# A change to a kernel

A Trainium2 kernel in raw Bass. Each change is traced through the code before it is run; then its result is given, and at the end why.

## The inputs

From the reference program:

~~~python
kernel_name = 'mk_prb_d2_jaxref_r8_40acb0'
~~~

The reference program's inputs, by name, type and shape:

~~~text
L0_attn_x: float32 [4, 512, 128]
L0_attn_W_disp: float32 [128, 256]
L0_attn_W_val: float32 [128, 128]
L0_attn_rel_pos_emb: float32 [64, 16]
L0_attn_W_strain: float32 [16, 16]
L0_attn_W_pos: float32 [16, 16]
L0_attn_W_bond: float32 [16, 1]
L0_attn_W_dmg: float32 [16, 16]
L0_attn_b_dmg: float32 [16]
L0_attn_W_dmg_out: float32 [16, 1]
L0_attn_b_dmg_out: float32 [1]
L0_attn_W_cproj: float32 [128, 128]
L0_ffn_scale: float32 [128]
L0_ffn_gate_w: float32 [16, 128]
L0_ffn_gate_b: float32 [16]
L0_ffn_mlp1_w: float32 [16, 256, 128]
L0_ffn_mlp1_b: float32 [16, 256]
L0_ffn_mlp2_w: float32 [16, 128, 128]
L0_ffn_mlp2_b: float32 [16, 128]
L1_attn_w_qkv: float32 [128, 384]
L1_attn_w_out: float32 [128, 128]
L1_ffn_rw1: float32 [128, 512]
L1_ffn_rb1: float32 [512]
L1_ffn_rw2: float32 [512, 8]
L1_ffn_rb2: float32 [8]
L1_ffn_W1: float32 [8, 128, 512]
L1_ffn_b1: float32 [8, 512]
L1_ffn_W2: float32 [8, 512, 128]
L1_ffn_b2: float32 [8, 128]
~~~

## The kernel

This version passes the check below. Parts that the changes do not touch are left out, as marked.

~~~python
from contextlib import ExitStack
import concourse.bass as bass
from concourse import mybir
F32 = mybir.dt.float32
F32R = mybir.dt.float32r
I32 = mybir.dt.int32
U32 = mybir.dt.uint32
BF16 = mybir.dt.bfloat16
ALU = mybir.AluOpType
ACT = mybir.ActivationFunctionType
AX = mybir.AxisListType
P = 128
B, T, C = 4, 512, 128
NT = T // P
TT = B * NT
H0, BD, HS = 16, 16, 8
WIN = 64
G = 2
HG = H0 // G
PAD = WIN - 1
TP = PAD + T + 1
JQ = WIN // 4
NG = 8
ORDER = (1, 0, 2, 3)
E0, K0, I0 = 16, 4, 128
LIMIT, ALPHA = 7.0, 1.702
H1, HD = 16, 8
HQ = 4
# ... lines 29 to 33 left out
ROWS = 4 * GROUPS * P
# ... lines 35 to 38 left out
RING = 4
WIDE = 3
BLK = 32
SPAN = BLK + WIN - 1
# ... lines 43 to 55 stand in the diff
SCALE1 = float(C) ** -0.5
# ... lines 57 to 63 left out
def chain_of(engine, count):
    def link(instruction):
        engine.wait_ge(count.sem, count.inc(instruction))
# ... lines 67 to 81 stand in the diff
    ctx = ExitStack()
    with ctx:
        def sb(name, shape, dt=F32, where=ctx):
            return where.enter_context(nc.sbuf_tensor(name, shape, dt))
# ... lines 86 to 89 left out
        ident = sb("ident", [P, P])
# ... lines 91 to 136 left out
def first_layer(nc, t_in, l0, sb, psum, sem, ident, ACC, nhalf, stats, mv, rstd, carried):
    x = t_in["L0_attn_x"].rearrange("b t c -> (b t) c").rearrange("(n p) c -> p n c", p=P)
    attT, wcp, route, b2r, d_zero, _ = carried
    xnT = sb("xnT", [P, B, TP], F32, l0)
    rows = sb("rows", [P, TT, XROW], F32, l0)
# ... lines 142 to 151 left out
    goali = sb("goali", [P, NTILE0], U32, l0)
# ... lines 153 to 158 left out
    index = sb("index", [E0, 32], F32, l0)
# ... lines 160 to 162 left out
    wad = sb("wad", [P, G, 2, P], F32, l0)
    PT = sb("PT", [P, WIN], F32, l0)
    lred = sb("lred", [P, 2, 4, 32], F32, l0)
    mz = sb("mz", [P, JQ, WIN], F32, l0)
    bdmg = sb("bdmg", [P, 1], F32, l0)
    bdo = sb("bdo", [P, 1], F32, l0)
    wval = sb("wval", [P, C], F32, l0)
    lones = sb("lones", [P, 4, 32], F32, l0)
# ... lines 171 to 176 stand in the diff
    d_attn_w, d_gate_w, d_mlp_w = sem("d_attn_w"), sem("d_gate_w"), sem("d_mlp_w")
    xs = nc.dram_tensor("xs", [ROWS, C], F32, kind="Internal").ap()
    carried[-1].append(xs)
    band = nc.dram_tensor("band", [NT, P, 32 * P], F32, kind="Internal").ap()
    xs0 = nc.dram_tensor("xs0", [ROWS0, XROW], F32, kind="Internal").ap()
# ... lines 182 to 190 stand in the diff
        tT = sb("tT", [P, B, T], F32, su)
        X = sb("X", [P, TT, C], F32, su)
        XN = sb("XN", [P, TT, C], F32, su)
        w1r = sb("w1r", [P, E0, C], F32, su)
        w2r = sb("w2r", [P, E0, C], F32, su)
        wdisp = sb("wdisp", [P, G, P], F32, su)
        wdispT = sb("wdispT", [P, G, P], F32, su)
        wrep = sb("wrep", [P, 2, BD], F32, su)
        wcol = sb("wcol", [P, 2], F32, su)
        wblk = sb("wblk", [P, 2, HG, BD], F32, su)
        rel = sb("rel", [WIN, BD], F32, su)
# ... lines 202 to 209 left out
        bpart = sb("bpart", [P, 4, P], BF16, su)
        mask8 = sb("mask8", [P, HG], F32, su)
        ones8 = sb("ones8", [P, HG], F32, su)
        mt = sb("mt", [WIN, WIN], F32, su)
        mt2 = sb("mt2", [WIN, JQ, 32, 4], F32, su)
        norms = sb("norms", [P, B, 2, NT], F32, su)
        gsc = sb("gsc", [P, TT, E0], F32, su)
        m8 = sb("m8", [P, TT, 8], F32, su)
        eq = sb("eq", [P, TT, E0], F32, su)
# ... lines 219 to 224 stand in the diff
        xn_ready, tf_ready = sem("xn_ready"), sem("tf_ready")
        xnT_pe, tT_pe, xnT_sb, tT_sb = sem("xnT_pe"), sem("tT_pe"), sem("xnT_sb"), sem("tT_sb")
        exp_ready, exp_done = sem("exp_ready"), sem("exp_done")
        mlp_pe, mlp_sb, mzt_pe, mzt_sb = sem("mlp_pe"), sem("mlp_sb"), sem("mzt_pe"), sem("mzt_sb")
        @block.sync
        def _(sp):
            for b in range(B):
                sp.dma_start(X[:, NT * b:NT * b + NT, :], x[:, NT * b:NT * b + NT, :]).then_inc(d_x[b], 16)
            with nc.allow_non_contiguous_dma(reason="small weights"):
                sp.dma_start(w1r[:], dram_rows(t_in["L0_ffn_mlp1_w"], 0, [[2 * C, I0], [2 * I0 * C, E0], [1, C]])).then_inc(d_mlp_w, 16)
                sp.dma_start(w2r[:], t_in["L0_ffn_mlp2_w"].rearrange("e h i -> h e i")).then_inc(d_mlp_w, 16)
                sp.dma_start(wval[:], t_in["L0_attn_W_val"]).then_inc(d_small, 16)
                for half in range(2):
                    sp.dma_start(wcp[64 * half:64 * half + 64, :, :],
                                 t_in["L0_attn_W_cproj"].rearrange("(g r) n -> r g n", g=G)).then_inc(d_small, 16)
                sp.dma_start(b2r[:], t_in["L0_ffn_mlp2_b"]).then_inc(d_small, 16)
            sp.wait_ge(small_pool, 3)
            zeros = Z[:, ZQ:JQ, :].rearrange("p q t -> p (q t)")
            flat = xs0.rearrange("(p n) c -> p (n c)", p=P)
# ... lines 244 to 249 stand in the diff
            sp.wait_ge(mlp_sb, 8)
            sp.dma_start(w2d.rearrange("e p c -> p e c"), w2T[:]).then_inc(d_small, 16)
        @block.gpsimd
        def _(pool):
            link = chain_of(pool, s_pool)
            link(pool.memset(ident[:], 0.0))
            pool.affine_select(out=ident[:], in_=ident[:], compare_op=ALU.not_equal, fill=1.0, base=0,
                               pattern=[[-1, P]], channel_multiplier=1).then_inc(small_pool, 1)
            link(pool.memset(nhalf[:], -0.5))
            link(pool.memset(ones8[:], 1.0))
            link(pool.affine_select(out=mask8[:], in_=ones8[:], compare_op=ALU.is_ge, fill=0.0, base=0,
# ... lines 261 to 266 stand in the diff
                                    base=-PAD, pattern=[[1, WIN]], channel_multiplier=1))
# ... lines 268 to 280 left out
            pool.tensor_copy(mt2[:], mt[:].rearrange("t (q j) -> t q j", j=4).unsqueeze(2).to_broadcast([WIN, JQ, 32, 4])
                             ).then_inc(small_pool, 1)
# ... lines 283 to 422 left out
        def _(pe):
            def rows(b):
# ... lines 425 to 496 left out
    items_reduced, banks_free = sem("items_reduced"), sem("banks_free")
    strain_ready, gelu_done, th_ready = sem("strain_ready"), sem("gelu_done"), sem("th_ready")
    tok_turned, tok_moved, h_ready, xg_ready, sig_ready, s_ready, y_ready, y_used = (
        sem(n) for n in ("moe_turned", "moe_moved", "h_ready", "xg_ready", "sig_ready", "s_ready", "y_ready", "y_used"))
    d_scatter, d_w2, goals_ready = sem("d_scatter0"), sem("d_w2_"), sem("goals_ready")
    d_xl, d_ys, d_w1 = ([sem(f"{what}_{n}_") for n in range(2)] for what in ("d_xl", "d_ys", "d_w1"))
    d_yg = (d_parts, d_w2)
# ... lines 504 to 507 left out
    d_in = [[sem(f"d_band_in{k}_{half}") for half in range(2)] for k in range(NT)]
    band_pe, band_act, band_dve, vw_pe, vw_sb, nd_pe, rc_ready, att_ready = (
        sem(n) for n in ("band_pe", "band_act", "band_dve", "vw_pe", "vw_sb", "nd_pe", "rc_ready", "att_ready"))
    wide_zero, side_pe, side_sb = sem("wide_zero"), sem("side_pe"), sem("side_sb")
# ... lines 512 to 518 stand in the diff
            a = ACC[:, t, :]
            ins = v.scalar_tensor_tensor(out=a, in0=yg[k % 2][:, t, :], scalar=gates0[:, k, t:t + 1], in1=a, op0=ALU.mult, op1=ALU.add)
        ins.then_inc(added, 1)
    def gate_values(pool):
        link = chain_of(pool, s_pool)
        for k in range(K0):
            link(pool.tensor_tensor(gt, key, top[:, :, k:k + 1].to_broadcast([P, TT, E0]), ALU.subtract))
            link(pool.tensor_scalar(gt, gt, 0.0, 1.0, ALU.is_equal, ALU.mult))
            link(pool.tensor_tensor(gt, gt, route[:], ALU.mult))
            for w in (8, 4, 2):
                link(pool.tensor_tensor(gt[:, :, 0:w], gt[:, :, 0:w], gt[:, :, w:2 * w], ALU.add))
# ... lines 530 to 543 stand in the diff
                since = attT[0:E0, 0, 1, 2 * I0:2 * I0 + 2 * NTILE0].rearrange("p (n t) -> p n t", n=2)
                own = attT[0:E0, 0, 1, 2 * I0 + 2 * NTILE0:2 * I0 + 3 * NTILE0]
            rest = ring[:, RING - 1, 0]
            halves = ring[:, RING - 1, 1].bitcast(BF16)
            third = rest.rearrange("p b t -> p (b t)").bitcast(BF16)[:, 0:B * T].rearrange("p (b t) -> p b t", b=B)
            parts = (halves[:, :, 0:T], halves[:, :, T:2 * T], third)
            LG = psum(f"LG{g}", [P, 2, 2, T], lp)
            SD = psum(f"SD{g}", [P, 2, T], lp)
            PH = psum(f"PH{g}", [P, T], lp)
            PY = psum(f"PY{g}", [P, 4, C], lp)
            block = lp.enter_context(nc.Block())
# ... lines 555 to 561 stand in the diff
                    if n >= 2:
                        sp.wait_ge(tok_turned, n - 1)
                        sp.wait_ge(goals_ready, n - 1)
                    sp.dma_start(xl[:, n % 2], xs0[4 * P * n:4 * P * n + 4 * P, :].rearrange("(n p) c -> p n c", p=P)).then_inc(d_xl[n % 2], 16)
                def weights1(n):
                    if n >= 2:
                        sp.wait_ge(h_ready, n - 1)
                    for a in range(4):
                        e = sp.value_load(owneri[0:1, 4 * n + a:4 * n + a + 1], min_val=0, max_val=E0 - 1)
                        sp.dma_start(w1s[:, n % 2, a, :], w1d[bass.ds(e, 1), :, :].rearrange("o p i -> p (o i)")).then_inc(d_w1[n % 2], 16)
                def weights2(n):
                    if n:
                        sp.wait_ge(y_ready, n)
# ... lines 575 to 586 stand in the diff
                                     zeros.rearrange("p q t -> p (q t)").rearrange("p (g r) -> p g r", g=NG)).then_inc(d_zero, 16)
                    flat = xs.rearrange("(p n) c -> p (n c)", p=P)
                    span = GROUPS * 4 * C // 4
                    for i in range(4):
# ... lines 591 to 619 stand in the diff
                def goals(n):
                    pool.wait_ge(d_xl[n % 2], 16 * (n // 2 + 1))
                    slots, pairs = xl[:, n % 2, :, C:C + K0], xl[:, n % 2, :, C + K0:XROW]
# ... lines 623 to 625 left out
                    link(pool.tensor_tensor(match[:, :, 0:2], match[:, :, 0:2], match[:, :, 2:4], ALU.add))
# ... lines 627 to 649 stand in the diff
                                                    bounds_check=ROWS0 - 1, oob_is_err=True).then_inc(d_scatter, 16)
                goals(groups[0])
                for n in groups:
# ... lines 653 to 668 stand in the diff
                    if it > 7:
                        return
# ... lines 671 to 677 stand in the diff
                    v.wait_ge(th_ready, Q0 + q + 1)
                    t0 = first_step(4 * q)
                    zq = Z[:, q, t0:T]
# ... lines 681 to 723 left out
                def move_out(n):
                    if n is not None:
                        v.wait_ge(y_ready, n + 1)
                        if n >= 2:
                            v.wait_ge(d_ys[n % 2], 64 * (n // 2))
# ... lines 729 to 735 stand in the diff
                    item(5, it)
                    move_out(before)
# ... lines 738 to 747 left out
                    move_out(A)
# ... lines 749 to 770 stand in the diff
                glu_out(moe_groups(g, 7)[1])
                move_out(moe_groups(g, 7)[1])
                logits(1, 15)
            @block.scalar
            def _(act):
                def gelu(n, it):
# ... lines 777 to 779 left out
                        return
# ... lines 781 to 787 stand in the diff
                    f = 2 * pe_item(g, it, n)
                    tiles = ring[:, slot, 0, :, t0:T]
                    act.wait_ge(sd_ready, f + 1)
                    act.activation(ring[:, slot, 1, 0:2, t0:T], SD[:, :, t0:T], ACT.Gelu).then_inc(sd_taken, 1)
                    act.activation(tiles, tiles, ACT.Gelu)
                    act.wait_ge(sd_ready, f + 2)
                    act.activation(ring[:, slot, 1, 2:4, t0:T], SD[:, :, t0:T], ACT.Gelu).then_inc(gelu_done, 1)
# ... lines 795 to 801 stand in the diff
                                   bias=bdo[:, 0:1], scale=0.5).then_inc(th_ready, 1)
                def sig(n):
                    if n is not None:
                        act.wait_ge(xg_ready, n + 1)
                        act.activation(t2[:], xg[:], ACT.Tanh, scale=ALPHA / 2).then_inc(sig_ready, 1)
                def body(it):
# ... lines 808 to 816 left out
                    gelu(8, it)
# ... lines 818 to 826 stand in the diff
                    body(it)
            @block.tensor
            def _(pe):
                def reduce(n, it):
# ... lines 831 to 835 left out
                    slot, par, t0 = n % RING, q % 2, first_step(j)
                    if n % 4 == 0:
                        pe.wait_ge(banks_free, Q0 + q + 1)
                    pe.wait_ge(gelu_done, N0 + j + 1)
                    for s in range(2):
                        for b in range(B):
                            mm = pe.matmul(LG[32 * b:32 * b + 32, par, s, t0:T], lred[:, s, n % 4, :], ring[:, slot, s, b, t0:T],
                                           start=(n % 4 == 0), stop=(n % 4 == 3))
                    mm.then_inc(items_reduced, 1)
# ... lines 845 to 863 stand in the diff
                                      start=True, stop=False)
                    for i in range(2):
                        for q in range(4):
                            mm = pe.matmul(SD[32 * q:32 * q + 32, i, t0:T], eyes[0:96, 4, :], DS[0:96, q, 2 * half + i, PAD + t0:PAD + T],
                                           start=False, stop=True)
                    mm.then_inc(sd_ready, 1)
                def count():
# ... lines 871 to 902 left out
                def expert_out(n):
                    if n is not None:
                        pe.wait_ge(s_ready, n + 1)
                        pe.wait_ge(d_w2, 64 * (n + 1))
                        pe.wait_ge(y_used, n)
                        for a in range(4):
                            mm = pe.matmul(PY[:, a, :], xg[:, P * a:P * a + P], w2s[:, a, :], start=True, stop=True)
                        mm.then_inc(y_ready, 1)
                def body(it):
                    A, B_ = moe_groups(g, it)
# ... lines 913 to 919 stand in the diff
                    strain(5, it, 0)
                    turn(B_)
                    strain(5, it, 1)
# ... lines 923 to 934 left out
                    strain(10, it, 0)
                    strain(10, it, 1)
                if g == 0:
# ... lines 938 to 953 stand in the diff
            rc = Z[:, 0, 0:2 * P].rearrange("p (a t) -> p a t", a=2)
            ZT = psum(f"ZT{g}", [P, JQ, P], sm)
            WB = psum(f"WB{g}", [P, 4, 4, P], sm)
            block = sm.enter_context(nc.Block())
            M0 = NT * g
# ... lines 959 to 962 left out
            def parts_of(k):
                return ((0, HALF), (HALF, NG)) if k == 0 else ((0, NG),)
            def scored(k):
# ... lines 966 to 971 stand in the diff
                if k == 0 and part == 0 or 0 < k < NT - 1:
                    return d_out[k], 16 * (g + 1)
                return d_out[NT - 1], 32 * g + (32 if k else 16)
# ... lines 975 to 979 left out
            def read(engine, k, half, only=None):
                engine.wait_ge(wide_zero, (WIDE + 1) * g + min(k, WIDE - 1) + 1)
                if k >= WIDE:
                    engine.wait_ge(band_pe, 8 * (M0 + k - WIDE + 1))
                for part, (f, l) in enumerate(parts_of(k)):
                    if only not in (None, part):
                        continue
                    engine.wait_ge(*written(k, part))
# ... lines 988 to 1003 stand in the diff
                def write(k):
                    for part, (f, l) in enumerate(parts_of(k)):
# ... lines 1006 to 1011 stand in the diff
# ... lines 1012 to 1015 left out
                if g == G - 1:
                    for k in range(2):
# ... lines 1018 to 1023 stand in the diff
                v.tensor_tensor(zh, zh, mz[:], ALU.add).then_inc(zm_ready, 1)
                def weigh(k):
                    m, par = M0 + k, k % 2
# ... lines 1027 to 1030 left out
                    for f, l in parts_of(k):
                        v.tensor_reduce(mx[:, par, 4 * f:4 * l], zt[:, 4 * f:4 * l], AX.XY, ALU.max).then_inc(mx_ready, 1)
                        v.wait_ge(mx_ready, 5 * g + (k + 1 if k else f // HALF) + 1)
                        v.tensor_tensor(diffs[par][:, 4 * f:4 * l], zt[:, 4 * f:4 * l],
                                        mx[:, par, 4 * f:4 * l].unsqueeze(2).unsqueeze(3).to_broadcast([P, 4 * (l - f), JQ, 4]),
                                        ALU.subtract).then_inc(zs_ready, 1)
                def turn(k):
                    if k == 0:
                        v.wait_ge(ex_ready, 5 * g + 5)
                    for i in range(1, 8, 2):
                        v.wait_ge(band_pe, 8 * (M0 + k) + i + 1)
                        v.tensor_copy(wtT[:, 4 * i:4 * i + 4, :], turned(i)).then_inc(band_dve, 1)
# ... lines 1043 to 1048 left out
                def bias(i):
                    v.wait_ge(side_pe, 2 * i + 2)
                    a = ACC[:, NT * i:NT * i + NT, :]
                    v.tensor_tensor(a, a, WB[:, 2], ALU.add).then_inc(side_sb, 1)
                for k in range(NT):
                    weigh(k)
                if g == G - 1:
                    for k in range(2):
                        add_rows(v, k, 0)
# ... lines 1058 to 1063 stand in the diff
                        bias(k)
# ... lines 1065 to 1069 left out
            def _(act):
                def weigh(k):
                    if k >= 2:
                        for part in range(len(parts_of(k - 2))):
                            act.wait_ge(*written(k - 2, part))
                    for f, l in parts_of(k):
                        act.wait_ge(zs_ready, 5 * g + (k + 1 if k else f // HALF) + 1)
                        act.activation(zs[:, k % 2, f:l].rearrange("p g s n -> p g n s"),
                                       diffs[k % 2].rearrange("p (g n) q j -> p g n (q j)", n=4)[:, f:l], ACT.Exp).then_inc(ex_ready, 1)
# ... lines 1079 to 1085 stand in the diff
                def values(k):
                    m, par = M0 + k, k % 2
# ... lines 1088 to 1094 left out
                def turn(k):
                    if k == 0:
                        act.wait_ge(ex_ready, 5 * g + 5)
                    for i in range(0, 8, 2):
                        act.wait_ge(band_pe, 8 * (M0 + k) + i + 1)
                        act.copy(wtT[:, 4 * i:4 * i + 4, :], turned(i)).then_inc(band_act, 1)
# ... lines 1101 to 1104 left out
                act.wait_ge(wide_zero, (WIDE + 1) * (g + 1))
# ... lines 1106 to 1115 stand in the diff
                    m, ti = M0 + k, ORDER[k]
# ... lines 1117 to 1120 left out
                    for q in range(JQ):
                        mm = pe.transpose(scored(k)[:, q, :], Z[:, q, P * ti:P * ti + P], ident[:])
                    mm.then_inc(zt_ready, 1)
# ... lines 1124 to 1130 stand in the diff
                    for n in range(NT):
                        t = NT * (i // 2) + n
                        if i % 2 == 0:
                            mm = pe.transpose(WB[0:E0, 2, n, :], route[:, t, :], ident[:])
                        else:
                            mm = pe.matmul(WB[:, 2, n, :], rtT[:, n, :], b2r[:], start=True, stop=True)
                    mm.then_inc(side_pe, 1)
# ... lines 1138 to 1145 left out
                def turn(k):
                    m, par = M0 + k, k % WIDE
                    for i in range(8):
                        for part, (f, l) in enumerate(parts_of(k)):
                            if i == f:
                                for half in range(2):
                                    pe.wait_ge(*landed(k, part, half))
                        before = max(4 * m + i // 2 - 1, 0)
# ... lines 1154 to 1160 stand in the diff
                    pe.wait_ge(band_act, 4 * m + 4)
# ... lines 1162 to 1186 left out
                values(0)
# ... lines 1188 to 1201 stand in the diff
    attT, wcp, route, b2r, d_zero, (xs,) = carried
    ys = nc.dram_tensor("ys", [ROWS, C], F32, kind="Internal").ap()
# ... lines 1204 to 1247 left out
    with ExitStack() as su:
# ... lines 1249 to 1252 left out
        S = [psum(f"sv{i}", [P, 512], su) for i in range(8)]
# ... lines 1254 to 1275 left out
        def _(pool):
# ... lines 1277 to 1295 left out
            def rows(lo, hi, dst):
# ... lines 1297 to 1372 left out
    KS = sb("KS", [P, 2, HQ, T], F32R, l1)
    QS = sb("QS", [P, 2, HQ, T], F32R, l1)
# ... lines 1375 to 1386 left out
    yo = sb("yo", [P, 2, 4, C], F32, l1)
# ... lines 1388 to 1437 left out
    for s in range(STAGES):
        for n in range(steps[s]):
            both = len(fronts[s]) > 0 and len(backs[s]) > 0
            for k, tasks in ((0, fronts[s]), (1, backs[s])):
                if n < len(tasks):
                    slot = k if both else n % 2
                    if k == 0 and s == 1 and n % 2 and n < START_STEP - 1:
                        slot = 3
# ... lines 1446 to 1463 left out
    def hi_of(b, name):
        slot = slot_of(b, name)
        return hi[slot if slot < 2 else int(name[1])]
    def pairs_of(b, name):
        slot = slot_of(b, name)
        return SS[:, slot, :, :] if slot < 2 else PHh[:].rearrange("p n a t -> p n (a t)")
    def bank_of(b, name):
        slot = slot_of(b, name)
# ... lines 1472 to 1520 left out
    def _(sp):
# ... lines 1522 to 1525 left out
        def store(n):
            sp.wait_ge(y_out, n + 1)
            sp.dma_start(ys[4 * P * n:4 * P * n + 4 * P, :].rearrange("(n p) c -> p n c", p=P), yo[:, n % 2, :, :]).then_inc(d_yo[n % 2], 16)
# ... lines 1529 to 1543 left out
        for kind, n in pieces:
# ... lines 1545 to 1554 left out
        for half in range(2):
# ... lines 1556 to 1560 left out
    def _(pool):
# ... lines 1562 to 1570 left out
        def ranks():
            pool.wait_ge(gate_ready, 1)
            before, tot = counts[:, 0], counts[:, 1]
# ... lines 1574 to 1609 left out
        def slots(k):
# ... lines 1611 to 1615 left out
        def scatter(k):
            for t in range(TT):
                pool.indirect_dma_start(xs[:, :], bass.IndirectOffsetOnAxis(ap=sloti[:, k, t:t + 1], axis=0), XN[:, t, :], None,
                                        bounds_check=ROWS - 1, oob_is_err=True).then_inc(d_scatter, 16)
# ... lines 1620 to 2123 left out
~~~

## The check

Each version is built for the chip and then run in the instruction-level simulator with its race detector on. The run must end, and the outputs must be finite and agree with the reference within bounds. A version can fail by a data race, a semaphore race, a deadlock, NaN or inf, wrong values, a read of memory that it has not written, or a refusal by the build. The simulator fills memory that was never written with NaN and refuses most reads of bytes that still belong to an earlier tile. The race detector takes semaphore waits and drains, with what follows from them, as order. Queue order serves between TensorE's matmuls and transposes, except in the row-tile case below; on another engine it does not order a compute instruction's write after an earlier compute instruction's read, whatever the distance. It also counts as data races, when nothing orders them, two engines on one PSUM bank and 32-partition quadrant, reads included; two matmuls from different row tiles of one tiling mode into one bank and quadrant; and two Pool instructions in which different Q7 cores both read or both write the same 16 partitions, the cores being counted from each operand's start partition. A wait on an engine's compute instruction covers its earlier compute instructions. Most reads of SBUF or PSUM bytes last written under another tensor's name are refused, padding included.

## Change 1, to the kernel above

~~~diff
--- before.py
+++ after.py
@@ -43,13 +43,13 @@
 PE_ITEMS = (1, 2, 4, 5, 7)
 FIRST_PE_ITEMS = (4, 5, 7)
 NPE = len(PE_ITEMS)
-LOOP_PE = 7 * NPE + len(FIRST_PE_ITEMS)
 TILES0 = B * T * K0 // P + E0 - 1
 GROUPS0 = -(-TILES0 // 4)
 NTILE0 = 4 * GROUPS0
 ROWS0 = NTILE0 * P
 ZQ = 12
-MOE_ITS = ((5, 6, 7), (0, 1, 2, 3, 4, 5, 6))
+MOE = ({5: (None, 0), 6: (1, 2), 7: (3, 4)},
+       {**{it: (5 + 2 * it, 6 + 2 * it) for it in range(7)}, 7: (19, None)})
 XROW = C + 2 * K0
 PAIRS0 = B * T * K0
 XZ = -(-NTILE0 * XROW // 2048)
@@ -67,15 +67,13 @@
     return link
 def first_step(j):
     return WIN - 4 - 4 * (j // 4)
-def pe_items(it):
-    return PE_ITEMS if it else FIRST_PE_ITEMS
+def pe_items(g, it):
+    return PE_ITEMS if g or it else FIRST_PE_ITEMS
 def pe_item(g, it, n):
-    return LOOP_PE * g + (NPE * it - NPE + len(FIRST_PE_ITEMS) if it else 0) + pe_items(it).index(n)
+    before = NPE * (8 * g + it) - (NPE - len(FIRST_PE_ITEMS) if g or it else 0)
+    return before + pe_items(g, it).index(n)
 def moe_groups(g, it):
-    if it not in MOE_ITS[g]:
-        return None, None
-    first = 2 * (len(MOE_ITS[0]) * g + MOE_ITS[g].index(it))
-    return first, first + 1
+    return MOE[g].get(it, (None, None))
 def dram_rows(tensor, offset, dims):
     return bass.AP(tensor=tensor.tensor, offset=tensor.offset + offset, ap=dims)
 def build(nc, t_in, out):
@@ -171,6 +169,9 @@
     eyes = sb("eyes", [P, 5, 32], BF16, l0)
     AD = sb("AD", [P, 2, B, TP], F32, l0)
     Z = sb("Z", [P, JQ, T], F32, l0)
+    DSf = sb("DSf", [P, 2 * B * TP], F32, l0)
+    DS = DSf[:].bitcast(BF16).rearrange("p (q b t) -> p q b t", q=4, b=B)
+    yo = rows[:].rearrange("p t x -> p (t x)")[:, 0:8 * C].rearrange("p (a n c) -> p a n c", a=2, n=4)
     d_x = [sem(f"d_x{b}") for b in range(B)]
     ad_pe, ad_sb, d_parts, parts_act, parts_dve = (
         sem(n) for n in ("ad_pe", "ad_sb", "d_parts", "parts_act", "parts_dve"))
@@ -182,9 +183,30 @@
     ys0 = nc.dram_tensor("ys0", [PAIRS0 + ROWS0, C], F32, kind="Internal").ap()
     w1d = nc.dram_tensor("w1d", [E0, P, I0], F32, kind="Internal").ap()
     w2d = nc.dram_tensor("w2d", [E0, P, C], F32, kind="Internal").ap()
+    onesd = nc.dram_tensor("onesd", [3, 4 * B * TP], BF16, kind="Internal").ap()
     d_xs0, d_small = sem("d_xs0"), sem("d_small")
     small_pe, small_act, small_dve, small_pool = sem("small_pe"), sem("small_act"), sem("small_dve"), sem("small_pool")
     s_pool, s_dve = Count(sem("su_pool")), Count(sem("su_dve"))
+    def ones_rows(sp):
+        sp.dma_start(DS[96:99].rearrange("p q b t -> p (q b t)"), onesd[:]).then_inc(d_parts, 16)
+    def clear_edges(pool):
+        pool.memset(DS[0:96, :, :, 0:PAD], 0.0)
+        pool.memset(DS[0:96, :, :, PAD + T:TP], 0.0).then_inc(small_pool, 1)
+    def send_parts(sp, g, parts):
+        for n, ready, count in ((0, parts_act, 1), (1, parts_act, 2), (2, parts_dve, 2)):
+            sp.wait_ge(ready, 2 * g + count)
+            for q in range(4):
+                sp.dma_start(DS[32 * n:32 * n + 32, q, :, PAD:PAD + T], parts[n][32 * q:32 * q + 32]).then_inc(d_parts, 16)
+    def strained(v, tile, j, s):
+        t0 = first_step(j)
+        extra = bdmg[:, 0:1] if s else PT[:, j:j + 1]
+        return v.scalar_tensor_tensor(out=tile[:, s, :, t0:T], in0=AD[:, s, :, j + t0:j + T], scalar=extra,
+                                      in1=AD[:, s, :, PAD + t0:PAD + T], op0=ALU.add, op1=ALU.subtract)
+    def store(pool, n):
+        pool.wait_ge(y_used, n + 1)
+        for a in range(4):
+            pool.indirect_dma_start(ys0[:, :], bass.IndirectOffsetOnAxis(ap=goali[:, 4 * n + a:4 * n + a + 1], axis=0), yo[:, n % 2, a, :],
+                                    None, bounds_check=PAIRS0 + ROWS0 - 1, oob_is_err=True).then_inc(d_ys[n % 2], 16)
     with ExitStack() as su:
         w1T = sb("w1T", [P, E0, I0], F32, su)
         w2T = sb("w2T", [P, E0, C], F32, su)
@@ -219,6 +241,7 @@
         c0 = sb("c0", [P, TT, E0], F32, su)
         c1 = sb("c1", [P, TT, E0], F32, su)
         small = sb("small", [P, 2, TT], F32, su)
+        onesb = sb("onesb", [P, 3 * 4 * B * TP // P], BF16, su)
         S = [psum(f"su{i}", [P, 512], su) for i in range(8)]
         block = su.enter_context(nc.Block())
         mv_ready, norm_ready = sem("mv_ready"), sem("norm_ready")
@@ -244,6 +267,9 @@
             for i in range(XZ):
                 w = min(2048, NTILE0 * XROW - 2048 * i)
                 sp.dma_start(flat[:, 2048 * i:2048 * i + w], zeros[:, 0:w]).then_inc(d_xs0, 16)
+            sp.dma_start(onesd.rearrange("r n -> (r n)").rearrange("(p n) -> p n", p=P), onesb[:]).then_inc(d_xs0, 16)
+            sp.wait_ge(d_xs0, 16 * (XZ + 1))
+            ones_rows(sp)
             sp.wait_ge(d_small, 64)
             sp.wait_ge(mlp_sb, 4)
             sp.dma_start(w1d.rearrange("e p i -> p e i"), w1T[:]).then_inc(d_small, 16)
@@ -261,6 +287,7 @@
                                     pattern=[[-BD, HG]], channel_multiplier=1))
             pool.affine_select(out=mask8[:], in_=mask8[:], compare_op=ALU.is_ge, fill=0.0, base=BD - 1,
                                pattern=[[BD, HG]], channel_multiplier=-1).then_inc(small_pool, 1)
+            pool.memset(onesb[:], 1.0)
             pool.memset(Z[:, ZQ:JQ, :], 0.0).then_inc(small_pool, 1)
             pool.wait_ge(small_pool, 3)
             link(pool.affine_select(out=mt[:], in_=Z[0:WIN, ZQ, 0:WIN], compare_op=ALU.is_ge, fill=MASKED,
@@ -512,7 +539,7 @@
     def fetch(sp, k):
         sp.dma_start(yg[k % 2], ys0[B * T * k:B * T * k + B * T, :].rearrange("(n p) c -> p n c", p=P)).then_inc(d_yg[k % 2], 16)
     def add_rows(v, k, half):
-        v.wait_ge(d_yg[k % 2], (192 * G, 64 * GROUPS0)[k % 2] + 16 * (k // 2 + 1))
+        v.wait_ge(d_yg[k % 2], (208 * G, 64 * GROUPS0)[k % 2] + 16 * (k // 2 + 1))
         if k or half:
             v.wait_ge(added, 2 * k + half)
         for t in range(8 * half, 8 * half + 8):
@@ -530,14 +557,12 @@
             link(pool.tensor_tensor(gates0[:, k, :], gt[:, :, 0], gt[:, :, 1], ALU.add))
     for g in range(G):
         with ExitStack() as lp:
+            ring = sb(f"ring{g}", [P, RING, 2, B, T], F32, lp)
             w1s = sb(f"w1s{g}", [P, 2, 4, I0], F32, lp)
             w2s = sb(f"w2s{g}", [P, 4, C], F32, lp)
             xl = sb(f"xl{g}", [P, 2, 4, XROW], F32, lp)
             xsT, t2 = attT[:, G - 1, 0, :], attT[:, G - 1, 1, :]
             xg = sb(f"xg{g}", [P, T], F32, lp)
-            yo = sb(f"yo{g}", [P, 2, 4, C], F32, lp)
-            ring = sb(f"ring{g}", [P, RING, 2, B, T], F32, lp)
-            DS = sb(f"DS{g}", [P, 4, B, TP], BF16, lp)
             if g == 0:
                 tiles_m, tiles_n = attT[0:E0, 0, 0, 2 * P:3 * P], attT[0:E0, 0, 0, 3 * P:3 * P + NTILE0]
                 tiles, held = attT[0:E0, 0, 0, T - 1:T], attT[0:E0, 0, 0, T - 1 - TT:T - 1]
@@ -555,7 +580,7 @@
             N0 = g * WIN
             Q0 = g * JQ
             PYf = PY[:].rearrange("p n c -> p (n c)")
-            groups = [n for it in MOE_ITS[g] for n in moe_groups(g, it)]
+            groups = [n for it in sorted(MOE[g]) for n in MOE[g][it] if n is not None]
             @block.sync
             def _(sp):
                 def tokens(n):
@@ -575,12 +600,14 @@
                     for a in range(4):
                         e = sp.value_load(owneri[0:1, 4 * n + a:4 * n + a + 1], min_val=0, max_val=E0 - 1)
                         sp.dma_start(w2s[:, a, :], w2d[bass.ds(e, 1), :, :].rearrange("o p c -> p (o c)")).then_inc(d_w2, 16)
-                sp.wait_ge(small_pool, 5 + 2 * g)
-                for n, ready, count in ((0, parts_act, 1), (1, parts_act, 2), (2, parts_dve, 2)):
-                    sp.wait_ge(ready, 2 * g + count)
-                    for q in range(4):
-                        sp.dma_start(DS[32 * n:32 * n + 32, q, :, PAD:PAD + T], parts[n][32 * q:32 * q + 32]).then_inc(d_parts, 16)
+                first, end = groups[0], groups[-1] + 1
+                if g:
+                    tokens(first)
+                    tokens(first + 1)
+                    weights1(first)
                 if g == 0:
+                    send_parts(sp, 0, parts)
+                    sp.wait_ge(small_pool, 5)
                     zeros = Z[:, ZQ:JQ, :]
                     for par in range(NT):
                         sp.dma_start(band[par].rearrange("p (g r) -> p g r", g=NG)[:, :, 4 * WIN:],
@@ -591,29 +618,20 @@
                         sp.dma_start(flat[:, span * i:span * i + span], zeros.rearrange("p q t -> p (q t)")[:, 0:span]).then_inc(d_zero, 16)
                     sp.wait_ge(d_small, 96)
                     sp.wait_ge(small_dve, 8)
-                first, end = groups[0], groups[-1] + 1
-                weights1(first)
+                if g == 0:
+                    weights1(first)
                 weights1(first + 1)
                 weights2(first)
                 if g == 0:
                     sp.wait_ge(d_scatter, 16 * TT * K0)
-                tokens(first)
-                tokens(first + 1)
-                for n in range(first, end, 2):
-                    if n > first:
-                        weights2(n)
+                    tokens(first)
+                    tokens(first + 1)
+                for n in groups:
                     if n + 2 < end:
                         weights1(n + 2)
                         tokens(n + 2)
-                        weights1(n + 3)
-                    weights2(n + 1)
-                    if n + 2 < end:
-                        tokens(n + 3)
-                for n in range(2):
-                    sp.wait_ge(d_ys[n], 64 * (end // 2))
-                if g == G - 1:
-                    fetch(sp, 0)
-                    fetch(sp, 1)
+                    if n + 1 < end:
+                        weights2(n + 1)
             @block.gpsimd
             def _(pool):
                 link = chain_of(pool, s_pool)
@@ -627,23 +645,16 @@
                     link(pool.tensor_tensor(goal[:], match[:, :, 0], match[:, :, 1], ALU.add))
                     link(pool.tensor_tensor(goal[:], goal[:], spare[:, 4 * n:4 * n + 4], ALU.add))
                     pool.tensor_copy(goali[:, 4 * n:4 * n + 4], goal[:]).then_inc(goals_ready, 1)
-                def store(n):
-                    pool.wait_ge(y_used, n + 1)
-                    for a in range(4):
-                        pool.indirect_dma_start(ys0[:, :], bass.IndirectOffsetOnAxis(ap=goali[:, 4 * n + a:4 * n + a + 1], axis=0), yo[:, n % 2, a, :],
-                                                None, bounds_check=PAIRS0 + ROWS0 - 1, oob_is_err=True).then_inc(d_ys[n % 2], 16)
                 if g == 0:
                     pool.sem_inc(items_reduced, RING)
                     pool.sem_inc(banks_free, 2)
-                pool.memset(DS[0:96, :, :, 0:PAD], 0.0)
-                pool.memset(DS[0:96, :, :, PAD + T:TP], 0.0).then_inc(small_pool, 1)
-                pool.memset(DS[96:99], 1.0).then_inc(small_pool, 1)
-                pool.wait_ge(small_pool, 6 + 2 * g)
+                    clear_edges(pool)
+                pool.wait_ge(small_pool, 5 + g)
                 for q in range(JQ - 1 if g else ZQ):
                     pool.memset(Z[:, q, 0:first_step(4 * q)], 0.0)
                 if g == 0:
                     pool.wait_ge(small_dve, 6)
-                    pool.wait_ge(d_xs0, 16 * XZ)
+                    pool.wait_ge(d_xs0, 16 * (XZ + 1))
                     for t in range(TT):
                         for k in range(K0):
                             pool.indirect_dma_start(xs0[:, :], bass.IndirectOffsetOnAxis(ap=sloti[:, t, k:k + 1], axis=0), rows[:, t, :], None,
@@ -653,16 +664,13 @@
                     if n < groups[-1]:
                         goals(n + 1)
                     pool.wait_ge(goals_ready, n + 1)
-                    store(n)
+                    if g or n < groups[-1]:
+                        store(pool, n)
             @block.vector
             def _(v):
                 link = chain_of(v, s_dve)
                 def strain(n, j, s):
-                    slot, t0 = n % RING, first_step(j)
-                    extra = bdmg[:, 0:1] if s else PT[:, j:j + 1]
-                    return v.scalar_tensor_tensor(out=ring[:, slot, s, :, t0:T], in0=AD[:, s, :, j + t0:j + T],
-                                                  scalar=extra, in1=AD[:, s, :, PAD + t0:PAD + T],
-                                                  op0=ALU.add, op1=ALU.subtract)
+                    return strained(v, ring[:, n % RING], j, s)
                 def item(n, it):
                     if n >= 8:
                         n, it = n - 8, it + 1
@@ -671,7 +679,7 @@
                     j = 8 * it + n
                     v.wait_ge(items_reduced, N0 + j + 1)
                     ins = strain(n, j, 0)
-                    if n not in pe_items(it):
+                    if n not in pe_items(g, it):
                         ins = strain(n, j, 1)
                     ins.then_inc(strain_ready, 1)
                 def logits(par, q):
@@ -729,7 +737,7 @@
                         v.tensor_copy(yo[:, n % 2], PY[:]).then_inc(y_used, 1)
                 def body(it):
                     A, B_ = moe_groups(g, it)
-                    before = moe_groups(g, it - 1)[1]
+                    before = moe_groups(g, it - 1)[1] if it else None
                     move_in(A)
                     glu_out(before)
                     item(4, it)
@@ -749,22 +757,21 @@
                     logits(0, 2 * it)
                     item(10, it)
                     item(11, it)
-                v.wait_ge(items_reduced, N0 + 1)
-                strain(0, 0, 0)
-                v.wait_ge(parts_act, 2 * g + 1)
-                v.tensor_tensor(rest, AD[:, 1, :, PAD:PAD + T], parts[0], ALU.subtract).then_inc(parts_dve, 1)
                 if g == 0:
+                    v.wait_ge(items_reduced, 1)
+                    strain(0, 0, 0)
+                    v.wait_ge(parts_act, 1)
+                    v.tensor_tensor(rest, AD[:, 1, :, PAD:PAD + T], parts[0], ALU.subtract).then_inc(parts_dve, 1)
                     expert_tiles()
-                strain(0, 0, 1).then_inc(strain_ready, 1)
-                if g == 0:
+                    strain(0, 0, 1).then_inc(strain_ready, 1)
                     token_slots()
-                v.wait_ge(parts_act, 2 * g + 2)
-                v.tensor_tensor(parts[2], rest, parts[1], ALU.subtract).then_inc(parts_dve, 1)
+                    v.wait_ge(parts_act, 2)
+                    v.tensor_tensor(parts[2], rest, parts[1], ALU.subtract).then_inc(parts_dve, 1)
                 item(1, 0)
                 if g == 0:
                     tile_tables()
                 item(2, 0)
-                v.wait_ge(d_parts, 192 * (g + 1))
+                v.wait_ge(d_parts, 208 * (g + 1))
                 item(3, 0)
                 for it in range(8):
                     body(it)
@@ -781,7 +788,7 @@
                     j, slot = 8 * it + n, n % RING
                     t0 = first_step(j)
                     act.wait_ge(strain_ready, N0 + j + 1)
-                    if n not in pe_items(it):
+                    if n not in pe_items(g, it):
                         tiles = ring[:, slot, :, :, t0:T]
                         act.activation(tiles, tiles, ACT.Gelu).then_inc(gelu_done, 1)
                         return
@@ -795,7 +802,7 @@
                 def tanh(par, q):
                     act.wait_ge(items_reduced, RING + N0 + 4 * q + 4)
                     if (g, q) == (0, ZQ):
-                        act.wait_ge(d_xs0, 16 * XZ)
+                        act.wait_ge(d_xs0, 16 * (XZ + 1))
                         act.wait_ge(d_zero, 128)
                     t0 = first_step(4 * q)
                     act.activation(Z[:, q, t0:T], LG[:, par, 1, t0:T], ACT.Tanh,
@@ -818,9 +825,10 @@
                     gelu(9, it)
                     sig(B_)
                     tanh(1, 2 * it + 1)
-                act.copy(parts[0], AD[:, 1, :, PAD:PAD + T]).then_inc(parts_act, 1)
-                act.wait_ge(parts_dve, 2 * g + 1)
-                act.copy(parts[1], rest).then_inc(parts_act, 1)
+                if g == 0:
+                    act.copy(parts[0], AD[:, 1, :, PAD:PAD + T]).then_inc(parts_act, 1)
+                    act.wait_ge(parts_dve, 1)
+                    act.copy(parts[1], rest).then_inc(parts_act, 1)
                 gelu(0, 0)
                 gelu(1, 0)
                 for it in range(8):
@@ -845,19 +853,19 @@
                 def strain(n, it, half):
                     if n >= 8:
                         n, it = n - 8, it + 1
-                    if it > 7 or n not in pe_items(it):
+                    if it > 7 or n not in pe_items(g, it):
                         return
                     j = 8 * it + n
                     t0 = first_step(j)
                     if half:
                         pe.wait_ge(sd_taken, pe_item(g, it, n) + 1)
-                    elif n != pe_items(it)[0]:
-                        pe.wait_ge(gelu_done, N0 + 8 * it + pe_items(it)[pe_items(it).index(n) - 1] + 1)
+                    elif n != pe_items(g, it)[0]:
+                        pe.wait_ge(gelu_done, N0 + 8 * it + pe_items(g, it)[pe_items(g, it).index(n) - 1] + 1)
                     elif it:
                         pe.wait_ge(gelu_done, N0 + 8 * it - 8 + PE_ITEMS[-1] + 1)
-                    if n == FIRST_PE_ITEMS[0] and it == 0 and half == 0:
-                        pe.wait_ge(small_pool, 6 + 2 * g)
-                        pe.wait_ge(d_parts, 192 * (g + 1))
+                    if n == pe_items(g, 0)[0] and it == 0 and half == 0:
+                        pe.wait_ge(small_pool, 5 + g)
+                        pe.wait_ge(d_parts, 208 * (g + 1))
                     for i in range(2):
                         for q in range(4):
                             pe.matmul(SD[32 * q:32 * q + 32, i, t0:T], eyes[0:99, q, :], DS[0:99, q, 2 * half + i, j + t0:j + T],
@@ -913,7 +921,7 @@
                     reduce(1, it)
                     hidden(A)
                     strain(4, it, 0)
-                    expert_out(moe_groups(g, it - 1)[1])
+                    expert_out(moe_groups(g, it - 1)[1] if it else None)
                     reduce(2, it)
                     strain(4, it, 1)
                     reduce(3, it)
@@ -938,16 +946,26 @@
                     count()
                     starts()
                     tables()
+                strain(1, 0, 0)
+                strain(1, 0, 1)
                 reduce(0, 0)
                 turn(moe_groups(g, 0)[0])
+                strain(2, 0, 0)
+                strain(2, 0, 1)
                 for it in range(8):
                     body(it)
                 expert_out(moe_groups(g, 7)[1])
         with ExitStack() as sm:
+            two = sb(f"wide{g}", [P, 2, NG, P, 4], F32, sm)
+            wide = (two[:, 1], DSf[:, 0:NG * P * 4].rearrange("p (g r n) -> p g r n", g=NG, r=P), two[:, 0])
             vp = sb(f"vp{g}", [P, 2, 8, HG, 32], F32, sm)
             zs = sb(f"zs{g}", [P, 2, NG, WIN, 4], F32, sm)
+            first_item = two[:, 0].rearrange("p g r n -> p (g r n)").rearrange("p (s b t) -> p s b t", s=2, b=B)
+            rest = zs[:, 0].rearrange("p g s n -> p (g s n)").rearrange("p (b t) -> p b t", b=B)
+            halves = zs[:, 1].rearrange("p g s n -> p (g s n)").bitcast(BF16).rearrange("p (b t) -> p b t", b=B)
+            third = zs[:, 0].rearrange("p g s n -> p (g s n)").bitcast(BF16)[:, 0:B * T].rearrange("p (b t) -> p b t", b=B)
+            parts = (halves[:, :, 0:T], halves[:, :, T:2 * T], third)
             rtT = chosen_key[0:E0].rearrange("p a t e -> p (a t e)").rearrange("p (n t) -> p n t", n=NT)
-            wide = sb(f"wide{g}", [P, WIDE, NG, P, 4], F32, sm)
             wtT = sb(f"wtT{g}", [P, 32, P], F32, sm)
             diffs = [wtT[:, 16 * n:16 * n + 16, :].rearrange("p a t -> p (a t)").rearrange("p (n q j) -> p n q j", n=32, j=4) for n in range(2)]
             mx = sb(f"mx{g}", [P, 2, 32], F32, sm)
@@ -966,6 +984,8 @@
                 return WF if k % 2 else ZT[:]
             def turned(i):
                 return banks[i % 4]
+            def sides(k):
+                return (((0,), (1, 2, 3)), ((4,), ()), ((5,), (6,)), ((7,), ()))[k] if g == 0 else ((2 * k,), (2 * k + 1,))
             def summed(k):
                 return ZT[:, 8:12, :] if k % 2 else WB[:, 3]
             def written(k, part):
@@ -988,16 +1008,20 @@
                     for s0 in range(0, 64, BLK):
                         r0 = 64 * half + s0
                         rows = dram_rows(band, (k * P + r0) * 32 * P + 4 * P * f, [[32 * P - 4, BLK], [4 * P, l - f], [1, 4 * SPAN]])
-                        engine.dma_start(wide[r0:r0 + BLK, k % WIDE, f:l, s0:s0 + SPAN, :].rearrange("r g s n -> r g (s n)"), rows
+                        engine.dma_start(wide[k % WIDE][r0:r0 + BLK, f:l, s0:s0 + SPAN, :].rearrange("r g s n -> r g (s n)"), rows
                                          ).then_inc(landed(k, part, half)[0], 16)
             @block.gpsimd
             def _(pool):
+                if g == 0:
+                    store(pool, MOE[0][7][1])
                 for n in range(WIDE):
-                    pool.memset(wide[:, n], 0.0).then_inc(wide_zero, 1)
+                    pool.memset(wide[n], 0.0).then_inc(wide_zero, 1)
                 pool.memset(vp[:], 0.0).then_inc(wide_zero, 1)
                 for k in range(NT):
                     read(pool, k, 1)
                 if g == 0:
+                    pool.wait_ge(band_pe, 8 * (M0 + 2))
+                    clear_edges(pool)
                     gate_values(pool)
             @block.sync
             def _(sp):
@@ -1006,6 +1030,11 @@
                         sp.wait_ge(ex_ready, 5 * g + (k + 2 if k else part + 1))
                         sp.dma_start(band[k].rearrange("p (g r) -> p g r", g=NG)[:, f:l, 0:4 * WIN],
                                      zs[:, k % 2, f:l].rearrange("p g s n -> p g (s n)")).then_inc(written(k, part)[0], 16)
+                if g == G - 1:
+                    for n in range(2):
+                        sp.wait_ge(d_ys[n], 32 * GROUPS0)
+                    fetch(sp, 0)
+                    fetch(sp, 1)
                 write(0)
                 read(sp, 0, 0, 0)
                 write(1)
@@ -1018,6 +1047,10 @@
                         sp.wait_ge(added, 2 * k + 2)
                         fetch(sp, k + 2)
                 read(sp, NT - 1, 0)
+                if g == 0:
+                    sp.wait_ge(band_pe, 8 * (M0 + 2))
+                    ones_rows(sp)
+                    send_parts(sp, 1, parts)
             @block.vector
             def _(v):
                 zh = Z[:, :, 0:WIN]
@@ -1058,6 +1091,16 @@
                         add_rows(v, k, 1)
                 for k in range(NT):
                     turn(k)
+                    if (g, k) == (0, 1):
+                        v.wait_ge(parts_act, 3)
+                        v.tensor_tensor(rest, AD[:, 1, :, PAD:PAD + T], parts[0], ALU.subtract).then_inc(parts_dve, 1)
+                    if (g, k) == (0, 2):
+                        v.wait_ge(parts_act, 4)
+                        v.tensor_tensor(parts[2], rest, parts[1], ALU.subtract).then_inc(parts_dve, 1)
+                    if (g, k) == (0, 3):
+                        strained(v, first_item, 0, 1)
+                        v.wait_ge(ad_sb, 16)
+                        strained(v, first_item, 0, 0).then_inc(strain_ready, 1)
                     divide(k)
                     if g == G - 1:
                         v.wait_ge(added, 2 * max(k, 1) + 2)
@@ -1079,7 +1122,7 @@
                 def side(i):
                     if g < G - 1:
                         act.wait_ge(ad_pe, 8 + i + 1)
-                        act.copy(AD[:, i // 4, i % 4, PAD:PAD + T], WB[:, 2].rearrange("p n t -> p (n t)")).then_inc(ad_sb, 1)
+                        act.copy(AD[:, 1 - i // 4, i % 4, PAD:PAD + T], WB[:, 2].rearrange("p n t -> p (n t)")).then_inc(ad_sb, 1)
                     elif i % 2 == 0:
                         act.wait_ge(side_pe, i + 1)
                         act.copy(rtT, WB[0:E0, 2]).then_inc(side_sb, 1)
@@ -1106,10 +1149,19 @@
                 values(0)
                 for k in range(NT):
                     turn(k)
-                    side(2 * k)
+                    for i in sides(k)[0]:
+                        side(i)
                     if k + 1 < NT:
                         values(k + 1)
-                    side(2 * k + 1)
+                    if (g, k) == (0, 1):
+                        act.wait_ge(ad_sb, 12)
+                        for n in (NT - 2, NT - 1):
+                            act.wait_ge(*written(n, 0))
+                        act.copy(parts[0], AD[:, 1, :, PAD:PAD + T]).then_inc(parts_act, 1)
+                        act.wait_ge(parts_dve, 3)
+                        act.copy(parts[1], rest).then_inc(parts_act, 1)
+                    for i in sides(k)[1]:
+                        side(i)
             @block.tensor
             def _(pe):
                 def weigh(k):
@@ -1124,7 +1176,7 @@
                 def side(i):
                     if g < G - 1:
                         pe.wait_ge(ad_sb, 8 + i)
-                        pe.matmul(WB[:, 2].rearrange("p n t -> p (n t)"), wad[:, 1, i // 4, :], xnT[:, i % 4, PAD:PAD + T],
+                        pe.matmul(WB[:, 2].rearrange("p n t -> p (n t)"), wad[:, 1, 1 - i // 4, :], xnT[:, i % 4, PAD:PAD + T],
                                   start=True, stop=True).then_inc(ad_pe, 1)
                         return
                     pe.wait_ge(side_sb, i)
@@ -1154,7 +1206,7 @@
                         if before:
                             pe.wait_ge(band_dve if i % 2 else band_act, before)
                         for n in range(4):
-                            mm = pe.transpose(turned(i)[:, n, :], wide[:, par, i, :, n], ident[:])
+                            mm = pe.transpose(turned(i)[:, n, :], wide[par][:, i, :, n], ident[:])
                         mm.then_inc(band_pe, 1)
                 def gather(k):
                     m, par = M0 + k, k % 2
@@ -1188,14 +1240,16 @@
                 pe.wait_ge(zs_ready, 5 * g + 5)
                 keep_busy(pe, ZT[:, 0, :], ident, 20)
                 for k in range(NT):
-                    if k == 1:
+                    if k == 1 and g == G - 1:
                         keep_busy(pe, ZT[:, 0, :], ident, 12)
                     turn(k)
-                    side(2 * k)
+                    for i in sides(k)[0]:
+                        side(i)
                     if k + 1 < NT:
                         values(k + 1)
                     gather(k)
-                    side(2 * k + 1)
+                    for i in sides(k)[1]:
+                        side(i)
                 if g == G - 1:
                     keep_busy(pe, ZT[:, 0, :], ident, 7)
 def second_layer(nc, t_in, out, l1, sb, psum, sem, ident, ACC, nhalf, stats, mv, rstd, carried):
~~~

### Trace

1. Hunks, in order.
- `MOE` replaces `MOE_ITS`, and `pe_items`/`pe_item` take g. This alters the iterations that the groups run in and the counts on `sd_ready` and `sd_taken`.
- `DSf`/`DS` move to l0, and `yo` becomes a view of `rows`.
- New: `onesd`, `onesb`, and the helpers `ones_rows`, `clear_edges`, `send_parts`, `strained` and `store`.
- `d_parts` counts 208 per g. `d_xs0` gains 16.
- Loop: `ring` is allocated first. The SP order changes. The parts work and item 0 become g == 0 only. The PE gains strains 1 and 2 before the body.
- sm: `two` is allocated first, and `wide[1]` lies in `DSf`. `first_item`, `rest`, `halves` and `third` are overlays. The parts work and item 0 for g = 1 are done here. `sides` and the swapped `AD` index change the side order.

2. Counts of the MOE tables. TILES0 = 64 + 15 = 79 and GROUPS0 = 20. g = 0 runs groups 0, 1..2, 3..4. g = 1 runs (5,6) to (17,18), then 19. `store` posts 4 × 16 = 64 per group, ten groups per parity, so the final `32 * GROUPS0` = 640 matches. `move_out(6)` waits for `d_ys[0]` at 192, which groups 0, 2 and 4 give; group 4 is stored by the first pool line in sm of g = 0.

3. Does `yo` over `rows` clash with the scatter that reads `rows`? SP has `sp.wait_ge(d_scatter, 16 * TT * K0)` before `tokens(first)`. The first `yo` write follows `y_ready`, which follows those tokens. It is ordered, and the view keeps the name `rows`; 1024 of 2176 floats fit.

4. Ones. `onesb` holds 27648/128 = 216 elements per partition, and `onesd` is 3 × 9216, the same total. The memset of `onesb` stands before the Z memset that makes `small_pool` 3, and SP waits for 3. SP then waits for `d_xs0` at 16·(XZ+1), the full count, before reading `onesd`. `d_parts` gets 16 + 12·16 = 208 per g, so 208 and 416 fit, as does `208 * G` in `add_rows`, which shares that semaphore.

5. `small_pool`: 4 in setup, 5 from the first `clear_edges`, 6 from the one in sm. `5 + g` matches on Pool and PE.

6. Reuse of `DSf` as `wide[1]`. Only k = 1 uses index 1. `clear_edges` and `ones_rows` wait for `band_pe` at 8·2 = 16, that is after turn(1) has read it, and PE had waited for its DMAs by `landed`. The three writers of DS touch disjoint parts: edges on rows 0:96, the middle of rows 0:96, and rows 96:99. No clash there.

7. Parts in sm, g = 0. ACT waits for `ad_sb` at 12 (8 + sides 0..3, which now write `AD[:, 1]`) and for the writes of k = 2 and 3, the last readers of `zs[:, 0]` and `zs[:, 1]`. DVE waits for `parts_act` 3 before `rest`; ACT waits for `parts_dve` 3; DVE waits for 4 before `third`. SP waits for 3, 4 and 4. Does this cycle with PE? ACT's wait needs side(3), which PE issues after turn(0). DVE has finished its turn(1) copies before it waits. ACT's values(2) needs PE after turn(1) and side(4), which those copies allow. No loop is seen in the printed lines.

8. `first_item` is `two[:, 0]`, that is `wide[2]`, used by k = 2 only. DVE writes it after turn(3), whose waits on `band_pe` 25 and up cover PE's turn(2). `wait_ge(ad_sb, 16)` precedes the s = 0 half. Then `strain_ready` goes to 65. The size is 8·128·4 = 4096 floats, equal to 2·4·512.

9. Who reads item 0 in the loop of g = 1? ACT runs `gelu(0, 0)`: j = 0, `act.wait_ge(strain_ready, 65)`, n = 0 not in `pe_items(1, 0)` = (1, 2, 4, 5, 7), so it runs `act.activation(tiles, tiles, ACT.Gelu)` with `tiles = ring[:, 0, :, :, 60:T]`. That `ring` is a new tensor, `sb(f"ring{g}", ...)`, named `ring1`.

10. Is slot 0 of `ring1` written before this under that name? DVE's `strain(0, 0, 0)` and `strain(0, 0, 1)` are now under `if g == 0:`. For g = 1 DVE starts with `item(1, 0)`, then 2 and 3, writing slots 1 to 3. The next item on slot 0 is item 4, which waits for items already reduced. The `parts` copies on slot 3 are also g == 0 only. So nothing writes `ring1` slot 0 first.

11. Could the bytes still be there? `ring1` and `wide0` are each the first allocation of their scope, so slot 0 and `two[:, 0]` plausibly share an address; the placement is evidently meant to pass the data on. But the last writer then was `wide0`, another tensor's name, and the check refuses such a read. If the addresses differed, the bytes would be another tensor's or unwritten instead. Either way the read is refused.

12. Remaining places. PE for g = 1: `pe_item(1, 0, 1)` = 5·8 − 2 = 38, the count after 3 + 7·5 = 38 items, so `sd_ready` 77 matches. strain(2) waits for `gelu_done` 66, after item 1. `DS` keeps its name through `DSf`, so its reads close. SP: `weights1(n + 2)` needs `h_ready` n + 1 and `weights2(n + 1)` needs `y_ready` n + 1, and both come from group n already fed. For space, the loop drops 4096 bytes of `yo` and sm trades 16384 bytes of wide for `DSf`; setup gains about 18.9 KB, and its total cannot be formed from the printed lines.

13. The fault at steps 9 to 11 is met on every schedule, at the first ACT Gelu of the second loop. No earlier certain fault was found; setup space is the open point. The forecast is a refused read of bytes that `ring1` never wrote and that still belong to the tile `wide0`.

Verdict before the run: it reads memory that it has not written, or goes out of bounds (chance of passing: 7 in 100).

### Result

The version failed with a data race.

~~~text
RaceCondition: Single-core race (core 0)
WRITE(ring0) without proper synchronization with prior op READ(w1T) that updates d_small to 80, but this WRITE only waited on d_small >= 64. The prior op is SDMA packets on HWDGE queue of SP (qSPDynamicHW) engines 0,1,2,3,4,5,6,7,8,9,10,11,12,13,14,15 (#18 on engine 0).
Prior Instruction I-74 :  SP DMACopy wait:S[mlp_sb]>=4 out=[dt.float32@w1d_set:[[128, 128], [16384, 16], [1, 128]]] in=[dt.float32@w1T_set:[[2048, 128], [128, 16], [1, 128]]] queue=qSPDynamicHW mode=Copy oob_is_err=True cce_op=AluOpType.bypass single_packet=False ant_dge_precooked=True  update:S[d_small]+=16
Current Instruction I-1512 : DVE TensorScalarPtr wait:S[items_reduced]>=1 out=[dt.float32@ring0_set+60:[[16384, 128], [512, 4], [1, 452]]] in=[dt.float32@AD_set+60:[[4608, 128], [576, 4], [1, 452]], dt.float32@PT_set:[[64, 128], [1, 1]], dt.float32@AD_set+123:[[4608, 128], [576, 4], [1, 452]]] op0=AluOpType.add reverse0=False op1=AluOpType.subtract reverse1=False apply_transpose=False is_tensor_scalar_addr=False is_scalar_tensor_tensor=True is_tensor_tensor_scan=False negate_second_output=False 
~~~

## Trying a fix

The write that only waited on `d_small` >= 64 is DVE's `strain(0, 0, 0)`, I-1512; the read it meets is SP's `w1T` to `w1d` DMA, which raises `d_small` to 80. Allocating `ring` first puts slot 0, 16384 bytes, over `w1T` and `w2T`, 8192 bytes each. Both stores may outlive setup; SP alone waits for 96. DVE must wait for 96, since half 1 meets the `w2T` store. Delaying DVE only here keeps the placement that the change uses. The same address overlay carries the fault of trace steps 9 to 11: `gelu(0, 0)` reads `ring1`, last written as `wide0`. One `ring` tensor in `l0`, allocated after setup, with `two`, `vp` and `zs` as views, keeps name and data together without extra space.

~~~diff
--- before.py
+++ after.py
@@ -556,7 +556,7 @@
                 link(pool.tensor_tensor(gt[:, :, 0:w], gt[:, :, 0:w], gt[:, :, w:2 * w], ALU.add))
             link(pool.tensor_tensor(gates0[:, k, :], gt[:, :, 0], gt[:, :, 1], ALU.add))
+    ring = sb("ring", [P, RING, 2, B, T], F32, l0)
     for g in range(G):
         with ExitStack() as lp:
-            ring = sb(f"ring{g}", [P, RING, 2, B, T], F32, lp)
             w1s = sb(f"w1s{g}", [P, 2, 4, I0], F32, lp)
             w2s = sb(f"w2s{g}", [P, 4, C], F32, lp)
@@ -759,4 +759,5 @@
                     item(11, it)
                 if g == 0:
+                    v.wait_ge(d_small, 96)
                     v.wait_ge(items_reduced, 1)
                     strain(0, 0, 0)
@@ -957,9 +958,9 @@
                 expert_out(moe_groups(g, 7)[1])
         with ExitStack() as sm:
-            two = sb(f"wide{g}", [P, 2, NG, P, 4], F32, sm)
+            two = ring[:, 0:2].rearrange("p a s b t -> p a (s b t)").rearrange("p a (g r n) -> p a g r n", g=NG, r=P)
             wide = (two[:, 1], DSf[:, 0:NG * P * 4].rearrange("p (g r n) -> p g r n", g=NG, r=P), two[:, 0])
-            vp = sb(f"vp{g}", [P, 2, 8, HG, 32], F32, sm)
-            zs = sb(f"zs{g}", [P, 2, NG, WIN, 4], F32, sm)
-            first_item = two[:, 0].rearrange("p g r n -> p (g r n)").rearrange("p (s b t) -> p s b t", s=2, b=B)
+            vp = ring[:, 2].rearrange("p s b t -> p (s b t)").rearrange("p (a i h n) -> p a i h n", a=2, i=8, h=HG)
+            zs = ring[:, 3].rearrange("p s b t -> p (s b t)").rearrange("p (a g r n) -> p a g r n", a=2, g=NG, r=WIN)
+            first_item = ring[:, 0]
             rest = zs[:, 0].rearrange("p g s n -> p (g s n)").rearrange("p (b t) -> p b t", b=B)
             halves = zs[:, 1].rearrange("p g s n -> p (g s n)").bitcast(BF16).rearrange("p (b t) -> p b t", b=B)
~~~

The wait for 96 covers both setup stores, which need nothing from the loop, so it adds no cycle. The views hold 8192, 4096 and 4096 floats per partition, exactly the four ring slots, so likely the addresses and totals stay as they were. The `zs` DMAs still in flight are met by `d_parts` 416 before item 3. Risks are a left-out use of `vp` that a view does not serve, and another race or value fault hidden so far. Chance of passing: 66 in 100.

The patched version failed with a data race.

~~~text
RaceCondition: Single-core race (core 0)
WRITE(DSf) without proper synchronization with prior op WRITE(DSf) which is Pool instruction #45, but this WRITE is only synchronized with Pool instructions through #44. The current op is SDMA packets on HWDGE queue of SP (qSPDynamicHW) engines 0,1,2,3,4,5,6,7,8,9,10,11,12,13,14,15 (#20 on engine 0).
The two writes touch different bytes of one aligned 4-byte SBUF block, which the hardware read-modify-writes as a unit.
Prior Instruction I-1173 :  PL Memset out=[dt.bfloat16@DSf_set:[[9216, 96], [576, 16], [1, 63]]] mode=Const constant=0 
[cut]
~~~

### A second try, on top of the first

The `w1T` race is gone and one that it hid now shows; the first patch left this part alone. The message pairs SP's write into `DSf` with Pool #45, I-1173, the memset of `DS[0:96, :, :, 0:PAD]`; it is cut after that. The memset ends at bf16 element 62, and `send_parts` writes elements 63 to 574. Elements 62 and 63 share one 4-byte block, as do 574 and 575, the latter in the right edge. Trace step 6 took disjoint bytes for enough. Change 1 moved SP's `small_pool` wait behind the first parts. `send_parts` must wait for the edges of its own g: count 5 in the loop, 6 in sm. Waiting inside it also mends the call for g = 1, which has the same gap.

~~~diff
--- before.py
+++ after.py
@@ -194,4 +194,5 @@
         pool.memset(DS[0:96, :, :, PAD + T:TP], 0.0).then_inc(small_pool, 1)
     def send_parts(sp, g, parts):
+        sp.wait_ge(small_pool, 5 + g)
         for n, ready, count in ((0, parts_act, 1), (1, parts_act, 2), (2, parts_dve, 2)):
             sp.wait_ge(ready, 2 * g + count)
~~~

The second memset of `clear_edges` raises `small_pool`, so 5 and 6 cover both edges before any middle write. The first clear waits for no part, and the one in sm needs `band_pe` 16, which PE gives without the new parts, so no cycle arises. Row blocks 96:99 start and end on whole 4-byte blocks. A later race, or a left-out use of the `vp` and `zs` views, could still show; neither has run yet. Chance of passing: 72 in 100.

The patched version passed the check.

The run confirms both waits and the ring views together under the check; the patched version was not run on a chip, and no hunk was tested alone. Both races are cured by real order. DVE's first strain gives up its overlap with the two weight stores, and the parts DMAs theirs with the edge clears. Pool could instead wait for `d_small` 96 before its `sem_inc` of `items_reduced`. The later `sp.wait_ge(small_pool, 5)` is now redundant.

## Why change 1 failed

Two rules of the check decide the case. Waits, not issue, give order: a compute instruction's write into bytes that an SP DMA still reads needs a wait from which that DMA's completion follows. Before the change `w1s`, `w2s`, `xl`, `xg` and `yo` came first in the loop scope, 16640 bytes in all, beyond the 16384 of the two weight tensors, and `w1s` was loaded only after SP's wait for 96.

A compute write and a DMA write into one aligned 4-byte block of SBUF, when nothing orders them, count as a clash even where their bytes differ, as the second message says of Pool's memset and SP's DMA. There `sp.wait_ge(small_pool, 5 + 2 * g)`, ahead of the parts, had protected the edges.

A run on the chip of the version with change 1 alone could go wrong too: the Trainium skill's DMA page gives only the completion semaphore as order, so `w1d` could receive strain values (not run).

The trace in hindsight. Step 13 went wrong, and the verdict with it: it stated "No earlier certain fault was found" and forecast a refused read in the second loop, while a data race stands at DVE's first write of the first loop. Step 12, which should have caught it, checked counts, waits and space sums, but not addresses. Step 1 had recorded "`ring` is allocated first", but no step asked which setup bytes the ring would now cover. Step 11 compared `ring1` with `wide0` by order of allocation; the same comparison of `ring0` with `w1T`, each printed first in its scope, was open to it.

Step 6 went wrong as well: it ended with "No clash there" from disjoint elements, and did not ask whether `PAD` = 63 elements of two bytes end on a 4-byte boundary. The dropped wait for `small_pool` stands in the diff.

Step 8 has a slip on which nothing rests: DVE's turn(3) takes the odd i, so its waits on `band_pe` begin at 26, not 25.

The fault of steps 9 to 11 comes later in the program; no run reached it before it was mended, so it is not shown by any run. The patched version does not have it: `first_item` is `ring[:, 0]`, so item 0 is written under the name that Gelu reads.

To carry over. When an allocation is moved to the front of a scope, set its byte range against the tensors of the scope just closed, and for each one still read or written by a DMA find the completion wait that reaches the engine of the first new write. When a wait between two writers of different elements is dropped or moved behind one of them, check that they share no aligned 4-byte block.
